# A change to a kernel

A Trainium2 kernel in Tile. Each change is traced through the code before it is run; then its result is given, and at the end why.

## The inputs

From the reference program:

~~~python
kernel_name = 'mk_adaln_ffn_d2_seqx_r8_12a081'
~~~

The reference program's inputs, by name, type and shape:

~~~text
x: float32 [8, 128, 512]
itok_B_2_6: int32 [8]
itok_B_0_23: int32 [8]
L0_cond_W_gate: float32 [1376, 512]
L0_cond_W_up: float32 [1376, 512]
L0_cond_W_down: float32 [512, 1376]
L0_cond_A_gate: float32 [1, 16, 16, 512]
L0_cond_B_gate: float32 [1, 16, 1376, 16]
L0_cond_A_up: float32 [1, 16, 16, 512]
L0_cond_B_up: float32 [1, 16, 1376, 16]
L0_cond_A_down: float32 [1, 16, 16, 1376]
L0_cond_B_down: float32 [1, 16, 512, 16]
L0_ffn_gate_w: float32 [1792, 512]
L0_ffn_gate_su: float32 [1792, 4]
L0_ffn_gate_sv: float32 [4, 512]
L0_ffn_up_w: float32 [1792, 512]
L0_ffn_up_su: float32 [1792, 4]
L0_ffn_up_sv: float32 [4, 512]
L0_ffn_down_w: float32 [512, 1792]
L0_ffn_down_su: float32 [512, 4]
L0_ffn_down_sv: float32 [4, 1792]
L1_cond_W: float32 [512, 512]
L1_cond_b: float32 [512]
L1_cond_lora_As: float32 [32, 512, 16]
L1_cond_lora_Bs: float32 [32, 16, 512]
L1_ffn_gate_q: int32 [1792, 512]
L1_ffn_gate_s: float32 [1792, 4]
L1_ffn_up_q: int32 [1792, 512]
L1_ffn_up_s: float32 [1792, 4]
L1_ffn_down_q: int32 [512, 1792]
L1_ffn_down_s: float32 [512, 14]
~~~

## The kernel

This version passes the check below.

~~~python
from contextlib import ExitStack
import concourse.bass as bass
import concourse.tile as tile
from concourse import mybir
from concourse._compat import with_exitstack
F32 = mybir.dt.float32
F32R = mybir.dt.float32r
I32 = mybir.dt.int32
AF = mybir.ActivationFunctionType
ALU = mybir.AluOpType
P = 128
NB = 8
T = 1024
TB = 512
NTB = T // TB
G = 32
NG = P // G
TG = T // NG
H = 512
KC = H // P
R = 16
F0 = 1376
NF0 = 11
F0P = NF0 * P
FF = 1792
NF = FF // P
RS = 4
CA = 2 * KC + NF0
B_WIDTH = 2 * F0P + H
AHEAD = 3
QBUFS = 10
LAG = 2
@with_exitstack
def kernel_body(
    ctx: ExitStack,
    tc: tile.TileContext,
    xT: bass.AP,
    idx0: bass.AP,
    idx0_rows: bass.AP,
    idx1: bass.AP,
    idx1_rows: bass.AP,
    c_gu: bass.AP,
    c_down: bass.AP,
    c_a: bass.AP,
    c_b: bass.AP,
    f_gu: bass.AP,
    f_down: bass.AP,
    f_s: bass.AP,
    f_si: bass.AP,
    l_w: bass.AP,
    l_b: bass.AP,
    l_a: bass.AP,
    l_bm: bass.AP,
    q_gu: bass.AP,
    s_gu: bass.AP,
    q_down: bass.AP,
    s_down: bass.AP,
    out: bass.AP,
):
    nc = tc.nc
    nc_mm = nc.tensor.matmul
    in_order = tc.keep_in_program_order
    def mm(*args, **kwargs):
        in_order(nc_mm(*args, **kwargs))
    def pool(stack, name: str, side: str, bufs: int = 1):
        return stack.enter_context(
            tc.tile_pool(name=name, side=side, bufs=bufs, reuse_waits="tile")
        )
    const = pool(ctx, "const", "left")
    scales = pool(ctx, "scales", "left", 3)
    left0, right0 = ExitStack(), ExitStack()
    wgu_pool = pool(left0, "wgu", "left", AHEAD + 2)
    wd_pool = pool(right0, "wd", "right", NF)
    f32_banks = ExitStack()
    psum = f32_banks.enter_context(
        tc.tile_pool(name="psum", bufs=8, space=bass.MemoryType.PSUM)
    )
    def bank(name: str):
        return psum.tile([P, TB], F32, tag="bank", name=name)
    def index_tiles(which: str, engine, idx: bass.AP, idx_rows: bass.AP):
        a = const.tile([P, NB], I32, tag=f"a_{which}", name=f"a_{which}")
        engine.dma_start(out=a, in_=idx.to_broadcast([P, NB]))
        b = const.tile([P, 1], I32, tag=f"b_{which}", name=f"b_{which}")
        engine.dma_start(out=b, in_=idx_rows)
        return a, b
    ix0 = index_tiles("0", nc.scalar, idx0, idx0_rows)
    x = [const.tile([P, T], F32, tag=f"x{k}", name=f"x{k}") for k in range(KC)]
    def load_x(engine, k: int, tb: int):
        engine.dma_start(out=x[k][:, bass.ts(tb, TB)], in_=xT[:, k, bass.ts(tb, TB)])
    partition = const.tile([P, NB], I32, tag="partition", name="partition")
    nc.gpsimd.iota(partition, pattern=[[0, NB]], base=0, channel_multiplier=1)
    rank = const.tile([P, 1], I32, tag="rank", name="rank")
    nc.vector.tensor_single_scalar(rank, partition[:, 0:1], R - 1, ALU.bitwise_and)
    def row_indices(which: str, ix):
        rows = []
        for name, of, times, plus in (("a", ix[0], P, partition), ("b", ix[1], R, rank)):
            to = const.tile(
                list(of.shape), I32, tag=f"{name}_rows_{which}", name=f"{name}_rows_{which}"
            )
            in_order(
                nc.vector.scalar_tensor_tensor(to, of, times, plus, op0=ALU.mult, op1=ALU.add)
            )
            rows.append(to)
        return rows
    a0_rows, b0_rows = row_indices("0", ix0)
    row_batch = const.tile([P, 1], I32, tag="row_batch", name="row_batch")
    nc.vector.tensor_single_scalar(row_batch, partition[:, 0:1], R * (NB // NTB - 1), ALU.bitwise_and)
    def batch_mask(layer: int, scale: float):
        m = const.tile([P, NB // NTB], F32, tag=f"mask_{layer}", name=f"mask_{layer}")
        for i in range(NB // NTB):
            nc.vector.tensor_scalar(
                m[:, i : i + 1], row_batch, float(R * i), scale, ALU.is_equal, ALU.mult
            )
        return m
    mask0 = batch_mask(0, 0.5)
    mask1 = batch_mask(1, 2.0)
    def gather_rows(to, table: bass.AP, rows):
        nc.gpsimd.indirect_dma_start(
            out=to, out_offset=None, in_=table,
            in_offset=bass.IndirectOffsetOnAxis(ap=rows, axis=0),
        )
    def gather_a(pool, name: str, table: bass.AP, rows, parts):
        a = [
            into.tile([P, n, NB * R], F32, tag=f"ga{i}_{name}", name=f"ga{i}_{name}")
            for i, (into, n) in enumerate(parts)
        ]
        chunks = sum(n for _, n in parts)
        for b in range(NB):
            one = pool.tile([P, chunks, R], F32, tag=f"ga1_{name}", name=f"ga1_{name}_{b}", bufs=4)
            gather_rows(one.rearrange("p c r -> p (c r)"), table, rows[:, b : b + 1])
            at = 0
            for to, (_, n) in zip(a, parts):
                nc.vector.tensor_copy(to[:, :, bass.ts(b, R)], one[:, at : at + n])
                at += n
        return a
    def gather_b(pool, name: str, table: bass.AP, rows, width: int):
        m = pool.tile([P, width], F32, tag=f"gb_{name}", name=f"gb_{name}")
        gather_rows(m, table, rows)
        return m
    def low_rank(pool, name: str, a, chunks, src, mask, ps=None):
        ps = bank(f"pt_{name}") if ps is None else ps
        for n, c in enumerate(chunks):
            for q in range(NG):
                mm(
                    ps[bass.ts(q, G), :TG], a[:, c, bass.ts(q, G)], src(n, q),
                    start=(n == 0), stop=(n == len(chunks) - 1),
                )
        t = pool.tile([P, TB], F32, tag=f"t_{name}", name=f"t_{name}")
        for pair in range(2):
            nc.vector.tensor_tensor(
                t[:, bass.ts(pair, TG)].rearrange("p (b s) -> p b s", b=2),
                ps[:, :TG].rearrange("p (b s) -> p b s", b=2),
                mask[:, 2 * pair : 2 * pair + 2].unsqueeze(2).to_broadcast([P, 2, TG // 2]),
                ALU.mult,
            )
        return t
    def expand(banks, b, columns, ts, fresh=(), more=()):
        for turn in range(len(banks)):
            for tb in range(NTB):
                i = (turn + tb) % len(banks)
                if banks[i][tb] is None:
                    continue
                rows = bass.ts(tb, P // NTB)
                mm(
                    banks[i][tb], b[rows, columns[i] : columns[i] + P], ts[i][rows, :],
                    start=(i, tb) in fresh, stop=(i, tb) not in more,
                )
    def weight_forms(engine, a11, a12, a21, a22, s1, s2, s4):
        in_order(engine.tensor_tensor(s1, a21, a22, ALU.add))
        engine.tensor_tensor(s2, s1, a11, ALU.subtract)
        engine.tensor_tensor(a21, a11, a21, ALU.subtract)
        engine.tensor_tensor(s4, a12, s2, ALU.subtract)
    def token_forms(pool, name: str, src, pinned: bool):
        first, second = (bass.ts(tb, TB) for tb in range(NTB))
        K2 = KC // 2
        b = {
            "11": [src[k][:, first] for k in range(K2)],
            "12": [src[k][:, second] for k in range(K2)],
            "21": [src[K2 + k][:, first] for k in range(K2)],
            "22": [src[K2 + k][:, second] for k in range(K2)],
        }
        for t, x1, x2 in (
            ("T3", "22", "12"), ("T1", "12", "11"), ("T2", "22", "T1"), ("T4", "21", "T2")
        ):
            b[t] = []
            for k in range(K2):
                to = pool.tile([P, TB], F32, tag=f"{t}{k}", name=f"{t}_{name}{k}")
                made = nc.vector.tensor_tensor(to, b[x1][k], b[x2][k], ALU.subtract)
                if pinned:
                    in_order(made)
                b[t].append(to)
        return b
    def product(ps, a, b, start: bool, stop: bool):
        for n, (w, src) in enumerate(zip(a, b)):
            mm(ps, w, src, start=start and n == 0, stop=stop and n == len(b) - 1)
    ready = {}
    def load_c(f: int):
        wgu = wgu_pool.tile([P, 2, KC, P], F32, tag="wgu", name=f"wgu_c{f}")
        if f == 0:
            for s in range(2):
                nc.sync.dma_start(out=wgu[:, s], in_=c_gu[f, :, s])
        else:
            nc.sync.dma_start(out=wgu, in_=c_gu[f])
        wd = wd_pool.tile([P, H], F32, tag="wd", name=f"wd_c{f}")
        ready["c", f] = wgu, wd
    def load_c_down(f: int):
        nc.sync.dma_start(out=ready["c", f][1], in_=c_down[f])
    def gate_up_forms(layer: str, f: int, engine):
        wgu, wd = ready[layer, f][:2]
        s = wgu_pool.tile([P, 3, KC // 2, P], F32, tag="s", name=f"s_{layer}{f}")
        k1, k2 = slice(0, KC // 2), slice(KC // 2, KC)
        g, u = wgu[:, 0], wgu[:, 1]
        weight_forms(engine, g[:, k1], g[:, k2], u[:, k1], u[:, k2], *(s[:, i] for i in range(3)))
        a = {
            1: g[:, k1], 2: g[:, k2], 7: u[:, k1], 4: u[:, k2],
            5: s[:, 0], 6: s[:, 1], 3: s[:, 2],
        }
        ready[layer, f] = {i: [w[:, k] for k in range(KC // 2)] for i, w in a.items()}, wd
    def finish_c(f: int):
        gate_up_forms("c", f, nc.vector if f < 2 else nc.gpsimd)
    fs = const.tile([P, 3, H], F32, tag="fs", name="fs")
    def load_f(f: int):
        wgu = wgu_pool.tile([P, 2, KC, P], F32, tag="wgu", name=f"wgu_f{f}")
        nc.sync.dma_start(out=wgu, in_=f_gu[f])
        wd = wd_pool.tile([P, H], F32, tag="wd", name=f"wd_f{f}")
        nc.sync.dma_start(out=wd, in_=f_down[f])
        si = scales.tile([P, 3, P], F32, tag="si", name=f"si_{f}")
        for s in range(3):
            nc.sync.dma_start(out=si[s * G : s * G + RS, s], in_=f_si[f, :, s])
        ready["f", f] = wgu, wd, si
    def finish_f(f: int):
        wgu, wd, si = ready["f", f]
        pw = [bank(f"pw_{f}_{s}") for s in range(3)]
        for k in range(KC):
            for s in range(3):
                rows, ks = slice(s * G, s * G + RS), bass.ts(k, P)
                sv, su = fs[rows, s, ks], si[rows, s, :]
                mm(pw[s][:, ks], *((su, sv) if s == 2 else (sv, su)), start=True, stop=True)
        for s in range(2):
            nc.vector.tensor_tensor(
                wgu[:, s].rearrange("p k f -> p (k f)"),
                wgu[:, s].rearrange("p k f -> p (k f)"), pw[s], ALU.mult,
            )
        nc.vector.tensor_tensor(wd, wd, pw[2], ALU.mult)
        gate_up_forms("f", f, nc.gpsimd)
    units = [("c", f) for f in range(NF0)] + [("f", f) for f in range(NF)]
    load = {"c": load_c, "f": load_f}
    finish = {"c": finish_c, "f": finish_f}
    def prepare(layer: str, f: int):
        n = units.index((layer, f))
        for ahead, do in ((AHEAD, load), (AHEAD - 1, finish)):
            if n + ahead < len(units):
                which, at = units[n + ahead]
                do[which](at)
    acts = {}
    def gate_up(act_pool, temps, layer: str, f: int, b, adapters=None, first=False, last=False):
        a = ready[layer, f][0]
        mul = (nc.vector if last else nc.gpsimd).tensor_tensor
        def temp(what: str):
            return temps.tile([P, TB], F32, tag=what, name=f"{what}_{layer}{f}", bufs=2)
        def new(i: int):
            return bank(f"p{i}_{layer}{f}")
        act = [act_pool.tile([P, TB], F32, tag="act", name=f"act_{layer}{f}_{tb}") for tb in range(2)]
        add = nc.vector.tensor_tensor
        done = adapters is None
        p1, u, v = temp("p1"), temp("u"), temp("v")
        ps = {}
        def of(i: int, src: str, stop: bool = True):
            ps[i] = new(i)
            product(ps[i], a[i], b[src], True, stop)
            return ps[i]
        nc.scalar.copy(p1, of(1, "11"))
        if first:
            of(3, "22", done)
            of(2, "21", done)
        add(u, of(6, "T2"), p1, ALU.add)
        add(v, of(7, "T3"), u, ALU.add)
        add(act[1], of(5, "T1"), v, ALU.add)
        add(u, ps[5], u, ALU.add)
        if not first:
            of(3, "22", done)
            of(2, "21", done)
        of(4, "T4", done)
        x2, x3, x4 = ps[2], ps[3], ps[4]
        if adapters is not None:
            x8 = new(8)
            adapters([[x2, x3], [x4, x8]], {(1, 1)})
        add(p1, x2, p1, ALU.add)
        nc.scalar.activation(p1, p1, AF.Silu)
        add(act[0], x4, v, ALU.add)
        mul(act[0], act[0], p1, ALU.mult)
        add(u, x3, u, ALU.add)
        nc.scalar.activation(u, u, AF.Silu)
        if adapters is not None:
            add(act[1], x8, act[1], ALU.add)
        mul(act[1], act[1], u, ALU.mult)
        for tb in range(NTB):
            acts[f, tb] = act[tb]
    def down(pool, layer: str, n: int, to, plus: bool, begin=None, adapters=None):
        pairs = n // 2
        K2 = KC // 2
        blocks = {"11": 0, "12": 1, "21": 2, "22": 3}
        b = {
            w: [acts[2 * j + i // 2, i % 2] for j in range(pairs)] for w, i in blocks.items()
        }
        a = {i: [] for i in range(1, 8)}
        for j in range(pairs):
            wd = [ready[layer, 2 * j + i][1] for i in range(2)]
            s = pool.tile([P, 3, H // 2], F32, tag=f"ds{j}", name=f"ds_{layer}{j}")
            halves = [w[:, bass.ts(i, H // 2)] for i in range(2) for w in wd]
            weight_forms(nc.gpsimd, *halves, *(s[:, i] for i in range(3)))
            for i, w in zip((1, 2, 7, 4, 5, 6, 3), (*halves, *(s[:, i] for i in range(3)))):
                a[i].append([w[:, bass.ts(m, P)] for m in range(K2)])
        def form(t: str, x1: str, x2: str, place):
            b[t] = []
            for j in range(pairs):
                out_ = place(j)
                (nc.vector if j % 2 else nc.gpsimd).tensor_tensor(
                    out_, b[x1][j], b[x2][j], ALU.subtract
                )
                b[t].append(out_)
        def at(o: int, tb: int):
            return to[o][:, bass.ts(tb, TB)]
        banks = {}
        def sums(i: int, m: int, src: str, into=None, start=True, single=None, stop=True):
            ps = banks[i, m] = bank(f"d{i}_{layer}{m}") if into is None else into
            alone = single is not None and n % 2
            product(
                ps, [w[m] for w in a[i]], b[src], start, stop and not alone,
            )
            if alone:
                leftover(ps, m, *single, False, stop)
            return ps
        def leftover(ps, m: int, row: int, tb: int, start: bool, stop: bool):
            wd = ready[layer, n - 1][1]
            mm(ps, wd[:, bass.ts(m + 2 * row, P)], acts[n - 1, tb], start=start, stop=stop)
        def plus_bank(o: int, tb: int, ps):
            nc.vector.tensor_tensor(at(o, tb), ps, at(o, tb), ALU.add)
        def temp(what: str, m: int):
            return pool.tile([P, TB], F32, tag=f"{what}{m}", name=f"{what}_{layer}{m}")
        u = [temp("du", m) for m in range(2)]
        v = [temp("dv", m) for m in range(2)]
        more = adapters is not None
        form("T3", "22", "12", lambda j: pool.tile([P, TB], F32, tag=f"dt{j}", name=f"dt_{layer}{j}"))
        for m in range(2):
            nc.scalar.copy(u[m], sums(1, m, "11"))
            if plus:
                nc.gpsimd.tensor_tensor(at(m, 0), at(m, 0), u[m], ALU.add)
        if begin is not None:
            begin()
        form("T1", "12", "11", lambda j: b["12"][j])
        for m in range(2):
            ps = sums(2, m, "21", None, True, (0, 0), not more)
            if more:
                extra = bank(f"d8_{layer}{m}")
                leftover(extra, m, 1, 1, True, False)
                adapters(m, [[ps, None], [None, extra]])
                nc.scalar.copy(at(m + 2, 1), extra)
            nc.vector.tensor_tensor(at(m, 0), ps, at(m, 0) if plus else u[m], ALU.add)
        for m in range(2):
            ps = sums(3, m, "22", None, True, (0, 1), not more)
            if more:
                banks[4, m] = bank(f"d4_{layer}{m}")
                adapters(m, [[None, ps], [banks[4, m], None]], {(1, 0)}, {(1, 0)})
            if plus:
                plus_bank(m, 1, ps)
            else:
                nc.scalar.copy(at(m, 1), ps)
        form("T2", "22", "T1", lambda j: b["22"][j])
        form("T4", "21", "T2", lambda j: b["21"][j])
        for m in range(2):
            ps = sums(7, m, "T3")
            nc.scalar.copy(v[m], ps)
            if plus:
                nc.gpsimd.tensor_tensor(at(m + 2, 0), at(m + 2, 0), v[m], ALU.add)
            nc.gpsimd.tensor_tensor(at(m + 2, 1), at(m + 2, 1), v[m], ALU.add)
        for m in range(2):
            ps = sums(5, m, "T1")
            plus_bank(m, 1, ps)
            plus_bank(m + 2, 1, ps)
        for m in range(2):
            ps = sums(6, m, "T2")
            nc.vector.tensor_tensor(u[m], ps, u[m], ALU.add)
            for o in (m, m + 2):
                nc.vector.tensor_tensor(at(o, 1), at(o, 1), u[m], ALU.add)
            nc.vector.tensor_tensor(at(m + 2, 0), at(m + 2, 0) if plus else v[m], u[m], ALU.add)
        for m in range(2):
            ps = sums(4, m, "T4", banks.get((4, m)), not more, (1, 0))
            plus_bank(m + 2, 0, ps)
    with ExitStack() as c_layer:
        act_c = pool(c_layer, "act_c", "right", 2 * NF0)
        l0 = pool(c_layer, "l0", "right")
        xf, top = ExitStack(), ExitStack()
        x_forms = pool(xf, "x_forms", "left")
        temps = pool(top, "temps_c", "right")
        load_x(nc.scalar, 0, 0)
        load_c(0)
        for k in range(1, KC):
            load_x(nc.scalar, k, 0)
        for k in reversed(range(KC)):
            load_x(nc.sync, k, 1)
        finish_c(0)
        b_x = token_forms(x_forms, "x", x, True)
        a0, a0_down = gather_a(temps, "0", c_a, a0_rows, [(temps, 2 * KC), (l0, NF0)])
        b0 = gather_b(temps, "0", c_b, b0_rows, B_WIDTH)
        b0_down = l0.tile([P, H], F32, tag="b0_down", name="b0_down")
        nc.vector.tensor_copy(b0_down, b0[:, 2 * F0P :])
        a1_rows, b1_rows = row_indices("1", index_tiles("1", nc.sync, idx1, idx1_rows))
        load_c(1)
        load_c_down(0)
        for s in range(3):
            nc.sync.dma_start(out=fs[s * G : s * G + RS, s], in_=f_s[:, s])
        load_c(2)
        finish_c(1)
        t0 = []
        def gate_up_adapters(f: int):
            def add(banks, fresh):
                if not t0:
                    t0.extend(
                        low_rank(
                            temps, name, a0, range(i * KC, (i + 1) * KC),
                            lambda k, q: x[k][:, bass.ts(q, TG)], mask0,
                        )
                        for i, name in enumerate(("g", "u"))
                    )
                expand(banks, b0, [s * F0P + f * P for s in range(2)], t0, fresh)
            return add
        for f in range(NF0):
            prepare("c", f)
            if f:
                load_c_down(f)
            gate_up(act_c, temps, "c", f, b_x, gate_up_adapters(f), f == 0, f == NF0 - 1)
        top.close()
        xf.close()
        h_pool = pool(left0, "h", "left")
        h = [h_pool.tile([P, T], F32, tag=f"h{k}", name=f"h{k}") for k in range(KC)]
        td = []
        def down_low_rank():
            td.append(
                low_rank(
                    l0, "d", a0_down, range(NF0),
                    lambda f, q: acts[f, q // 2][:, bass.ts(q % 2, TG)], mask0,
                )
            )
        def down_adapters(m: int, banks, fresh=(), more=()):
            expand(banks, b0_down, [m * P, (m + 2) * P], [td[0], td[0]], fresh, more)
        with ExitStack() as top:
            down(pool(top, "down_c", "right"), "c", NF0, h, False, down_low_rank, down_adapters)
    f_layer = ExitStack()
    act_f = pool(f_layer, "act_f", "right", 2 * NF)
    with ExitStack() as top:
        temps = pool(top, "temps_f", "right")
        b_h = token_forms(temps, "h", h, False)
        for f in range(NF):
            prepare("f", f)
            gate_up(act_f, temps, "f", f, b_h, last=f == NF - 1)
    left0.close()
    early = pool(ctx, "early", "left")
    def scales_by_feature():
        one = early.tile([P, P], F32, tag="one", name="one")
        nc.gpsimd.memset(one, 1.0)
        for sign in (1, -1):
            nc.gpsimd.affine_select(
                out=one, in_=one, pattern=[[-sign, P]], compare_op=ALU.is_ge,
                fill=0.0, base=0, channel_multiplier=sign,
            )
        g_rows = early.tile([NF * 2 * KC, P], F32, tag="g_rows", name="g_rows")
        nc.sync.dma_start(out=g_rows, in_=s_gu.rearrange("f (c p) -> (f c) p", p=P))
        d_rows = early.tile([NF, KC, P], F32, tag="d_rows", name="d_rows")
        nc.sync.dma_start(out=d_rows, in_=s_down.rearrange("f (k p) -> f k p", p=P))
        ps = bank("scales")
        n = NF * 2 * KC
        mm(ps[:, :n], g_rows, one[:n, :n], start=True, stop=True)
        sg = early.tile([P, NF, 2, KC], F32, tag="sg", name="sg")
        nc.vector.tensor_copy(sg.rearrange("p f s k -> p (f s k)"), ps[:, :n])
        ps = bank("scales_down")
        for o in range(KC):
            mm(
                ps[:, bass.ts(o, NF)], d_rows[:, o, :], one[:NF, :NF], start=True, stop=True
            )
        sd = early.tile([P, KC, NF], F32, tag="sd", name="sd")
        nc.vector.tensor_copy(sd.rearrange("p o f -> p (o f)"), ps[:, : KC * NF])
        return sg, sd
    lw = early.tile([P, KC, H], F32, tag="lw", name="lw")
    nc.sync.dma_start(out=lw, in_=l_w)
    lb = early.tile([P, KC], F32, tag="lb", name="lb")
    nc.sync.dma_start(out=lb, in_=l_b)
    b1 = gather_b(early, "1", l_bm, b1_rows, H)
    (a1,) = gather_a(early, "1", l_a, a1_rows, [(early, KC)])
    last_scales = []
    with ExitStack() as top:
        down(
            pool(top, "down_f", "right"), "f", NF, x, True,
            lambda: last_scales.extend(scales_by_feature()),
        )
    sg, sd = last_scales
    f_layer.close()
    right0.close()
    l1 = ctx.enter_context(tc.tile_pool(name="l1", side="right", bufs=1, reuse_waits="tile"))
    def load_q(f: int):
        wgu = l1.tile([P, 2, KC, P], F32R, tag="wgu_q", name=f"wgu_q{f}", bufs=QBUFS)
        nc.gpsimd.dma_start(out=wgu, in_=q_gu[f])
        wd = l1.tile([P, H], F32R, tag="wd_q", name=f"wd_q{f}", bufs=QBUFS)
        nc.gpsimd.dma_start(out=wd, in_=q_down[f])
        ready["q", f] = wgu, wd
    for f in range(QBUFS):
        load_q(f)
    f32_banks.close()
    in_pairs = ExitStack()
    pairs = in_pairs.enter_context(
        tc.tile_pool(name="pairs", bufs=4, space=bass.MemoryType.PSUM, reuse_waits="tile")
    )
    def pair(name: str):
        return pairs.tile([P, NTB, TB], F32, tag="pair", name=name)
    whole, halves = slice(0, T), [bass.ts(tb, TB) for tb in range(NTB)]
    parts = [
        [l1.tile([P, T], F32R, tag=f"{which}{k}", name=f"h_{which}{k}") for k in range(KC)]
        for which in ("hi", "lo")
    ]
    l_sums = {}
    def l_main(o: int, tb: int):
        if o not in l_sums:
            l_sums[o] = pair(f"l_{o}")
        for k in range(KC):
            in_order(
                nc.tensor.matmul(
                    l_sums[o][:, tb], lw[:, k, bass.ts(o, P)], x[k][:, bass.ts(tb, TB)],
                    start=(k == 0), stop=False,
                )
            )
    def l_finish(o: int):
        expand([[l_sums[o][:, tb] for tb in range(NTB)]], b1, [o * P], [tl])
        for tb, at in enumerate(halves):
            hi, lo = (part[o][:, at] for part in parts)
            ps, plus = l_sums[o][:, tb], lb[:, o : o + 1]
            nc.scalar.activation(hi, ps, AF.Identity, bias=plus)
            nc.vector.scalar_tensor_tensor(
                lo, ps, plus, hi.bitcast(F32), op0=ALU.add, op1=ALU.subtract
            )
    for o in range(2):
        l_main(o, 1)
    tl = low_rank(
        early, "l", a1, range(KC), lambda k, q: x[k][:, bass.ts(q, TG)], mask1, pair("pt_l")[:, 0]
    )
    for o in range(2):
        l_main(o, 0)
        l_finish(o)
    for o in range(2, KC):
        for tb in range(NTB):
            l_main(o, tb)
        l_finish(o)
    sums = {}
    def summed(ps, w, src, at):
        for n, part in enumerate(src):
            in_order(
                nc.tensor.matmul(ps, w, part[:, at], start=(n == 0), stop=(n == len(src) - 1))
            )
    def scaled(to, ps, scale, plus=None):
        if plus is None:
            in_order(nc.scalar.activation(to, ps, AF.Identity, scale=scale))
        else:
            in_order(
                nc.vector.scalar_tensor_tensor(
                    to, ps, scale, plus, op0=ALU.mult, op1=ALU.add
                )
            )
    def added(to, a, b, op):
        in_order(nc.gpsimd.tensor_tensor(to, a, b, op))
    def unit_tile(what: str, f: int, bufs: int, dtype=F32):
        return l1.tile([P, T], dtype, tag=what, name=f"{what}_{f}", bufs=bufs)
    def gate_or_up(f: int, s: int, k: int, at=whole, into=None):
        on_act = k == 0 or (s == 0 and k == 2)
        if on_act and (f, s, k) not in sums:
            sums[f, s, k] = unit_tile(f"sum{s}{k}", f, 2)
        to = sums[f, s, k - k % 2 if s == 0 else 0][:, at]
        w, src = ready["q", f][0][:, s, k, :], [part[k] for part in parts]
        if into is None:
            both = pair(f"gu{s}_q{f}_{k}")
            for tb in range(NTB):
                summed(both[:, tb], w, src, halves[tb])
            ps = both.rearrange("p b s -> p (b s)")
        else:
            summed(into, w, src, at)
            ps = into
        scaled(to, ps, sg[:, f, s, k : k + 1], None if on_act else to)
    def gate_added(f: int, at=whole):
        added(sums[f, 0, 0][:, at], sums[f, 0, 0][:, at], sums[f, 0, 2][:, at], ALU.add)
    def down_group(f: int, o: int, on_act=False, at=whole, into=None):
        w, src, scale = ready["q", f][1][:, bass.ts(o, P)], acts["q", f], sd[:, o, f : f + 1]
        if into is None:
            both = pair(f"d_q{f}_{o}")
            for tb in range(NTB):
                summed(both[:, tb], w, src, halves[tb])
            ps = both.rearrange("p b s -> p (b s)")
        else:
            summed(into, w, src, at)
            ps = into
        to = x[o][:, at]
        if on_act:
            if (f, o) not in ys:
                ys[f, o] = unit_tile("y", f"{f}_{o}", 2)
            scaled(ys[f, o][:, at], ps, scale)
        else:
            scaled(to, ps, scale, to)
    ys = {}
    def y_added(f: int, o: int, at=whole):
        added(x[o][:, at], x[o][:, at], ys[f, o][:, at], ALU.add)
    def silu(f: int, at=whole):
        if ("sil", f) not in sums:
            sums["sil", f] = unit_tile("sil_q", f, 2)
        in_order(nc.scalar.activation(sums["sil", f][:, at], sums[f, 0, 0][:, at], AF.Silu))
    def gated_q(f: int, at=whole):
        if ("q", f) not in acts:
            acts["q", f] = [unit_tile(f"act_{w}", f, 3, F32R) for w in ("hi", "lo")]
        up = sums[f, 1, 0][:, at]
        added(up, up, sums["sil", f][:, at], ALU.mult)
    def first_bits(f: int, at=whole):
        in_order(nc.scalar.copy(acts["q", f][0][:, at], sums[f, 1, 0][:, at]))
    def rest(f: int, at=whole):
        hi, lo = acts["q", f]
        added(lo[:, at], sums[f, 1, 0][:, at], hi[:, at].bitcast(F32), ALU.subtract)
    for f in range(NF - 1):
        d = f - LAG
        if d > 0 and d - 1 + QBUFS < NF:
            load_q(d - 1 + QBUFS)
        gate_or_up(f, 0, 0)
        gate_or_up(f, 0, 1)
        if f:
            gated_q(f - 1)
        if d >= 0:
            down_group(d, 0)
        gate_or_up(f, 0, 2)
        if f:
            first_bits(f - 1)
            rest(f - 1)
        gate_or_up(f, 0, 3)
        gate_added(f)
        if d >= 0:
            down_group(d, 1)
        for k in range(3):
            gate_or_up(f, 1, k)
        if d >= 0:
            down_group(d, 3, True)
            y_added(d, 3)
        silu(f)
        gate_or_up(f, 1, 3)
        if d >= 0:
            down_group(d, 2)
    in_pairs.close()
    last = ctx.enter_context(
        tc.tile_pool(name="last", bufs=8, space=bass.MemoryType.PSUM, reuse_waits="tile")
    )
    def single(name: str):
        return last.tile([P, TB], F32, tag="bank", name=name)
    def down_halves(f: int, o: int, on_act: bool):
        for tb, at in enumerate(halves):
            down_group(f, o, on_act, at, single(f"d_q{f}_{o}_{tb}"))
    def y_halves_added(f: int, o: int):
        for at in halves:
            y_added(f, o, at)
    f = NF - 1
    for tb, at in enumerate(halves):
        d = f - LAG + tb
        for s in range(2):
            for k in range(KC):
                gate_or_up(f, s, k, at, single(f"gu{s}_q{f}_{tb}_{k}"))
                if (s, k) == (0, 1):
                    if tb == 0:
                        gated_q(f - 1)
                        first_bits(f - 1)
                        rest(f - 1)
                    else:
                        first_bits(f, halves[0])
                        rest(f, halves[0])
                        down_halves(d, 1, True)
                        y_halves_added(d, 1)
                if (s, k) == (0, 3):
                    gate_added(f, at)
                if tb == 0 and k % 2 == 1:
                    o = 2 * s + k // 2
                    down_halves(d, o, o == 1)
                    if o == 1:
                        y_halves_added(d, o)
                if (s, k) == (1, 0):
                    silu(f, at)
        gated_q(f, at)
    down_halves(d, 3, True)
    first_bits(f, at)
    rest(f, at)
    y_halves_added(d, 3)
    down_halves(d, 0, False)
    down_halves(d, 2, False)
    for tb, at in enumerate(halves):
        for o in range(KC):
            on_act = tb == 0 and o % 2 == 1
            down_group(f, o, on_act, at, single(f"d_q{f}_{o}_{tb}"))
            if on_act:
                y_added(f, o, at)
            nc.sync.dma_start(out=out[:, o, at], in_=x[o][:, at])
def _layouts(inputs):
    import numpy as np
    a = {k: np.asarray(v) for k, v in inputs.items()}
    def padded(w, axis):
        grow = [(0, 0)] * w.ndim
        grow[axis] = (0, F0P - F0)
        return np.pad(w, grow)
    def gate_up(g, u):
        w = np.stack([g, u]).reshape(2, -1, P, KC, P)
        return w.transpose(1, 4, 0, 3, 2)
    def chunked_a(w):
        s, r, n = w.shape
        return w.reshape(s, r, n // P, P).transpose(0, 3, 2, 1)
    c = "L0_cond_"
    c_a = np.concatenate(
        [
            chunked_a(a[c + "A_gate"][0]),
            chunked_a(a[c + "A_up"][0]),
            chunked_a(padded(a[c + "A_down"][0], 2)),
        ],
        axis=2,
    )
    c_b = np.concatenate(
        [
            padded(a[c + "B_gate"][0].transpose(0, 2, 1), 2),
            padded(a[c + "B_up"][0].transpose(0, 2, 1), 2),
            a[c + "B_down"][0].transpose(0, 2, 1),
        ],
        axis=2,
    )
    f = "L0_ffn_"
    f_si = np.stack(
        [
            a[f + "gate_su"].reshape(NF, P, RS).transpose(0, 2, 1),
            a[f + "up_su"].reshape(NF, P, RS).transpose(0, 2, 1),
            a[f + "down_sv"].reshape(RS, NF, P).transpose(1, 0, 2),
        ],
        axis=2,
    )
    i = "L1_ffn_"
    s_gu = np.stack([a[i + "gate_s"], a[i + "up_s"]]).reshape(2, NF, P, KC)
    l_a = a["L1_cond_lora_As"].reshape(-1, KC, P, R).transpose(0, 2, 1, 3)
    laid = {
        "xT": a["x"].reshape(T, KC, P).transpose(2, 1, 0),
        "idx0": a["itok_B_2_6"].reshape(1, NB),
        "idx0_rows": np.repeat(a["itok_B_2_6"], R).reshape(P, 1),
        "idx1": a["itok_B_0_23"].reshape(1, NB),
        "idx1_rows": np.repeat(a["itok_B_0_23"], R).reshape(P, 1),
        "c_gu": gate_up(padded(a[c + "W_gate"], 0), padded(a[c + "W_up"], 0)),
        "c_down": padded(a[c + "W_down"], 1).T.reshape(NF0, P, H),
        "c_a": c_a.reshape(-1, CA * R),
        "c_b": c_b.reshape(-1, 2 * F0P + H),
        "f_gu": gate_up(a[f + "gate_w"], a[f + "up_w"]),
        "f_down": a[f + "down_w"].T.reshape(NF, P, H),
        "f_s": np.stack([a[f + "gate_sv"], a[f + "up_sv"], a[f + "down_su"].T], axis=1),
        "f_si": f_si,
        "l_w": a["L1_cond_W"].reshape(H, KC, P).transpose(2, 1, 0),
        "l_b": a["L1_cond_b"].reshape(KC, P).T,
        "l_a": l_a.reshape(-1, KC * R),
        "l_bm": a["L1_cond_lora_Bs"].reshape(-1, H),
        "q_gu": gate_up(a[i + "gate_q"], a[i + "up_q"]),
        "s_gu": s_gu.transpose(1, 0, 3, 2).reshape(NF, 2 * KC * P),
        "q_down": a[i + "down_q"].T.reshape(NF, P, H),
        "s_down": a[i + "down_s"].T,
    }
    return {k: np.ascontiguousarray(v) for k, v in laid.items()}
def kernel(**inputs):
    import numpy as np
    import concourse.bacc as bacc
    from concourse.bass_utils import run_bass_kernel_spmd
    nc = bacc.Bacc("TRN2", target_bir_lowering=False, num_devices=1)
    arrays, args = {}, []
    for name, v in _layouts(inputs).items():
        arrays[f"in_{name}_dram"] = v
        args.append(
            nc.dram_tensor(
                f"in_{name}_dram", v.shape, mybir.dt.from_np(v.dtype), kind="ExternalInput"
            ).ap()
        )
    args.append(nc.dram_tensor("out_0_dram", (P, KC, T), F32, kind="ExternalOutput").ap())
    with tile.TileContext(nc) as tc:
        kernel_body(tc, *args)
    r = run_bass_kernel_spmd(nc, [arrays], core_ids=[0])
    got = r.results[0]["out_0_dram"]
    return np.ascontiguousarray(got.transpose(2, 1, 0)).reshape(NB, T // NB, H)
~~~

## The check

Each version is built for the chip and then run in the instruction-level simulator with its race detector on. The run must end, and the outputs must be finite and agree with the reference within bounds. A version can fail by a data race, a semaphore race, a deadlock, NaN or inf, wrong values, a read of memory that it has not written, or a refusal by the build. The simulator fills memory that was never written with NaN and refuses most reads of bytes that still belong to an earlier tile. Tile gives a tile its slot at its first write; tiles of one tag take their slots in the order in which the code first writes them, while other ready work may be reordered; a deadlock over slots is found when the kernel is built.

## Change 1, to the kernel above

~~~diff
--- before.py
+++ after.py
@@ -114,6 +114,13 @@
         return m
     mask0 = batch_mask(0, 0.5)
     mask1 = batch_mask(1, 2.0)
+    pair_batch = const.tile([P, 1], I32, tag="pair_batch", name="pair_batch")
+    nc.vector.tensor_single_scalar(pair_batch, partition[:, 0:1], G - R, ALU.bitwise_and)
+    mask4 = const.tile([P, 2], F32, tag="mask4", name="mask4")
+    for i in range(2):
+        nc.vector.tensor_scalar(
+            mask4[:, i : i + 1], pair_batch, float(R * i), 0.5, ALU.is_equal, ALU.mult
+        )
     def gather_rows(to, table: bass.AP, rows):
         nc.gpsimd.indirect_dma_start(
             out=to, out_offset=None, in_=table,
@@ -253,7 +260,9 @@
                 which, at = units[n + ahead]
                 do[which](at)
     acts = {}
-    def gate_up(act_pool, temps, layer: str, f: int, b, adapters=None, first=False, last=False):
+    def gate_up(
+        act_pool, temps, layer: str, f: int, b, adapters=None, first=False, last=False, between=None
+    ):
         a = ready[layer, f][0]
         mul = (nc.vector if last else nc.gpsimd).tensor_tensor
         def temp(what: str):
@@ -277,26 +286,30 @@
         add(v, of(7, "T3"), u, ALU.add)
         add(act[1], of(5, "T1"), v, ALU.add)
         add(u, ps[5], u, ALU.add)
+        if between is not None:
+            between()
         if not first:
             of(3, "22", done)
             of(2, "21", done)
         of(4, "T4", done)
         x2, x3, x4 = ps[2], ps[3], ps[4]
-        if adapters is not None:
-            x8 = new(8)
-            adapters([[x2, x3], [x4, x8]], {(1, 1)})
-        add(p1, x2, p1, ALU.add)
-        nc.scalar.activation(p1, p1, AF.Silu)
-        add(act[0], x4, v, ALU.add)
-        mul(act[0], act[0], p1, ALU.mult)
-        add(u, x3, u, ALU.add)
-        nc.scalar.activation(u, u, AF.Silu)
-        if adapters is not None:
-            add(act[1], x8, act[1], ALU.add)
-        mul(act[1], act[1], u, ALU.mult)
+        def finish():
+            if adapters is not None:
+                x8 = new(8)
+                adapters([[x2, x3], [x4, x8]], {(1, 1)})
+            add(p1, x2, p1, ALU.add)
+            nc.scalar.activation(p1, p1, AF.Silu)
+            add(act[0], x4, v, ALU.add)
+            mul(act[0], act[0], p1, ALU.mult)
+            add(u, x3, u, ALU.add)
+            nc.scalar.activation(u, u, AF.Silu)
+            if adapters is not None:
+                add(act[1], x8, act[1], ALU.add)
+            mul(act[1], act[1], u, ALU.mult)
         for tb in range(NTB):
             acts[f, tb] = act[tb]
-    def down(pool, layer: str, n: int, to, plus: bool, begin=None, adapters=None):
+        return finish
+    def down(pool, layer: str, n: int, to, plus: bool, hooks, adapters=None):
         pairs = n // 2
         K2 = KC // 2
         blocks = {"11": 0, "12": 1, "21": 2, "22": 3}
@@ -334,6 +347,9 @@
         def leftover(ps, m: int, row: int, tb: int, start: bool, stop: bool):
             wd = ready[layer, n - 1][1]
             mm(ps, wd[:, bass.ts(m + 2 * row, P)], acts[n - 1, tb], start=start, stop=stop)
+        def hook(i: int):
+            if i in hooks:
+                hooks[i]()
         def plus_bank(o: int, tb: int, ps):
             nc.vector.tensor_tensor(at(o, tb), ps, at(o, tb), ALU.add)
         def temp(what: str, m: int):
@@ -346,8 +362,7 @@
             nc.scalar.copy(u[m], sums(1, m, "11"))
             if plus:
                 nc.gpsimd.tensor_tensor(at(m, 0), at(m, 0), u[m], ALU.add)
-        if begin is not None:
-            begin()
+        hook(1)
         form("T1", "12", "11", lambda j: b["12"][j])
         for m in range(2):
             ps = sums(2, m, "21", None, True, (0, 0), not more)
@@ -378,6 +393,7 @@
             ps = sums(5, m, "T1")
             plus_bank(m, 1, ps)
             plus_bank(m + 2, 1, ps)
+        hook(5)
         for m in range(2):
             ps = sums(6, m, "T2")
             nc.vector.tensor_tensor(u[m], ps, u[m], ALU.add)
@@ -401,8 +417,8 @@
             load_x(nc.sync, k, 1)
         finish_c(0)
         b_x = token_forms(x_forms, "x", x, True)
+        b0 = gather_b(temps, "0", c_b, b0_rows, B_WIDTH)
         a0, a0_down = gather_a(temps, "0", c_a, a0_rows, [(temps, 2 * KC), (l0, NF0)])
-        b0 = gather_b(temps, "0", c_b, b0_rows, B_WIDTH)
         b0_down = l0.tile([P, H], F32, tag="b0_down", name="b0_down")
         nc.vector.tensor_copy(b0_down, b0[:, 2 * F0P :])
         a1_rows, b1_rows = row_indices("1", index_tiles("1", nc.sync, idx1, idx1_rows))
@@ -413,23 +429,65 @@
         load_c(2)
         finish_c(1)
         t0 = []
+        b_rows4 = temps.tile([P, 2, F0P], F32, tag="b_rows4", name="b_rows4")
+        def rows4(tb: int, s: int):
+            return bass.ts(NTB * tb + s, G)
+        def arrange_b():
+            for q in range(NG):
+                for s in range(2):
+                    nc.sync.dma_start(
+                        out=b_rows4[rows4(q // 2, s), q % 2],
+                        in_=b0[bass.ts(q, G), bass.ts(s, F0P)],
+                    )
+        def gate_up_low_rank():
+            ps = bank("pt_gu")
+            for q2 in range(2):
+                for k in range(KC):
+                    for tb in range(NTB):
+                        for s in range(2):
+                            q = 2 * tb + q2
+                            mm(
+                                ps[rows4(tb, s), bass.ts(q2, TG)],
+                                a0[:, s * KC + k, bass.ts(q, G)], x[k][:, bass.ts(q, TG)],
+                                start=(k == 0), stop=(k == KC - 1),
+                            )
+            t = temps.tile([P, TB], F32, tag="t_gu", name="t_gu")
+            nc.vector.tensor_tensor(
+                t.rearrange("p (q b s) -> p q b s", q=2, b=2),
+                ps.rearrange("p (q b s) -> p q b s", q=2, b=2),
+                mask4.unsqueeze(1).unsqueeze(3).to_broadcast([P, 2, 2, TG // 2]), ALU.mult,
+            )
+            t0.append(t)
         def gate_up_adapters(f: int):
             def add(banks, fresh):
-                if not t0:
-                    t0.extend(
-                        low_rank(
-                            temps, name, a0, range(i * KC, (i + 1) * KC),
-                            lambda k, q: x[k][:, bass.ts(q, TG)], mask0,
-                        )
-                        for i, name in enumerate(("g", "u"))
-                    )
-                expand(banks, b0, [s * F0P + f * P for s in range(2)], t0, fresh)
+                for q2 in range(2):
+                    for tb in range(NTB):
+                        for s in range(2):
+                            rows = rows4(tb, s)
+                            mm(
+                                banks[s][tb][:, bass.ts(q2, TG)],
+                                b_rows4[rows, q2, bass.ts(f, P)], t0[0][rows, bass.ts(q2, TG)],
+                                start=(s, tb) in fresh, stop=(s, tb) in fresh or q2 == 1,
+                            )
             return add
+        first_unit = None
+        def finish_first():
+            gate_up_low_rank()
+            first_unit()
         for f in range(NF0):
             prepare("c", f)
             if f:
                 load_c_down(f)
-            gate_up(act_c, temps, "c", f, b_x, gate_up_adapters(f), f == 0, f == NF0 - 1)
+            else:
+                arrange_b()
+            finishing = gate_up(
+                act_c, temps, "c", f, b_x, gate_up_adapters(f), f == 0, f == NF0 - 1,
+                finish_first if f == 1 else None,
+            )
+            if f:
+                finishing()
+            else:
+                first_unit = finishing
         top.close()
         xf.close()
         h_pool = pool(left0, "h", "left")
@@ -445,7 +503,7 @@
         def down_adapters(m: int, banks, fresh=(), more=()):
             expand(banks, b0_down, [m * P, (m + 2) * P], [td[0], td[0]], fresh, more)
         with ExitStack() as top:
-            down(pool(top, "down_c", "right"), "c", NF0, h, False, down_low_rank, down_adapters)
+            down(pool(top, "down_c", "right"), "c", NF0, h, False, {1: down_low_rank}, down_adapters)
     f_layer = ExitStack()
     act_f = pool(f_layer, "act_f", "right", 2 * NF)
     with ExitStack() as top:
@@ -453,47 +511,41 @@
         b_h = token_forms(temps, "h", h, False)
         for f in range(NF):
             prepare("f", f)
-            gate_up(act_f, temps, "f", f, b_h, last=f == NF - 1)
+            gate_up(act_f, temps, "f", f, b_h, last=f == NF - 1)()
     left0.close()
     early = pool(ctx, "early", "left")
-    def scales_by_feature():
-        one = early.tile([P, P], F32, tag="one", name="one")
-        nc.gpsimd.memset(one, 1.0)
-        for sign in (1, -1):
+    one = early.tile([P, P], F32, tag="one", name="one")
+    in_order(nc.gpsimd.memset(one, 1.0))
+    for sign in (1, -1):
+        in_order(
             nc.gpsimd.affine_select(
                 out=one, in_=one, pattern=[[-sign, P]], compare_op=ALU.is_ge,
                 fill=0.0, base=0, channel_multiplier=sign,
             )
-        g_rows = early.tile([NF * 2 * KC, P], F32, tag="g_rows", name="g_rows")
-        nc.sync.dma_start(out=g_rows, in_=s_gu.rearrange("f (c p) -> (f c) p", p=P))
-        d_rows = early.tile([NF, KC, P], F32, tag="d_rows", name="d_rows")
-        nc.sync.dma_start(out=d_rows, in_=s_down.rearrange("f (k p) -> f k p", p=P))
+        )
+    g_rows = early.tile([NF * 2 * KC, P], F32, tag="g_rows", name="g_rows")
+    nc.sync.dma_start(out=g_rows, in_=s_gu.rearrange("f (c p) -> (f c) p", p=P))
+    d_rows = early.tile([NF, KC, P], F32, tag="d_rows", name="d_rows")
+    nc.sync.dma_start(out=d_rows, in_=s_down.rearrange("f (k p) -> f k p", p=P))
+    sg = early.tile([P, NF, 2, KC], F32, tag="sg", name="sg")
+    sd = early.tile([P, KC, NF], F32, tag="sd", name="sd")
+    def turn_scales():
         ps = bank("scales")
         n = NF * 2 * KC
         mm(ps[:, :n], g_rows, one[:n, :n], start=True, stop=True)
-        sg = early.tile([P, NF, 2, KC], F32, tag="sg", name="sg")
         nc.vector.tensor_copy(sg.rearrange("p f s k -> p (f s k)"), ps[:, :n])
         ps = bank("scales_down")
         for o in range(KC):
-            mm(
-                ps[:, bass.ts(o, NF)], d_rows[:, o, :], one[:NF, :NF], start=True, stop=True
-            )
-        sd = early.tile([P, KC, NF], F32, tag="sd", name="sd")
+            mm(ps[:, bass.ts(o, NF)], d_rows[:, o, :], one[:NF, :NF], start=True, stop=True)
         nc.vector.tensor_copy(sd.rearrange("p o f -> p (o f)"), ps[:, : KC * NF])
-        return sg, sd
     lw = early.tile([P, KC, H], F32, tag="lw", name="lw")
     nc.sync.dma_start(out=lw, in_=l_w)
     lb = early.tile([P, KC], F32, tag="lb", name="lb")
     nc.sync.dma_start(out=lb, in_=l_b)
     b1 = gather_b(early, "1", l_bm, b1_rows, H)
     (a1,) = gather_a(early, "1", l_a, a1_rows, [(early, KC)])
-    last_scales = []
     with ExitStack() as top:
-        down(
-            pool(top, "down_f", "right"), "f", NF, x, True,
-            lambda: last_scales.extend(scales_by_feature()),
-        )
-    sg, sd = last_scales
+        down(pool(top, "down_f", "right"), "f", NF, x, True, {5: turn_scales})
     f_layer.close()
     right0.close()
     l1 = ctx.enter_context(tc.tile_pool(name="l1", side="right", bufs=1, reuse_waits="tile"))
~~~

### Trace

1. The hunks in order.
- New `pair_batch` and `mask4` [128, 2] in `const`.
- `gate_up` gains `between`; its tail becomes the closure `finish`; touches tags `p1`, `u`, `v` (bufs 2), `act`, `bank` (bufs 8).
- `down` takes `hooks`, called as `hook(1)` and `hook(5)`.
- The `b0` gather moves before the `a0` gather.
- New `b_rows4` [128, 2, 1408] in `temps`, eight SBUF-to-SBUF DMAs, `gate_up_low_rank` (bank `pt_gu`, tile `t_gu`), new adapter matmuls; unit 0 finishes inside unit 1.
- `down_c` and the f-layer call are adapted.
- `one`, `g_rows`, `d_rows`, `sg`, `sd` are hoisted; `turn_scales` runs at `hook(5)`.

2. `mask4`. `G - R` = 16, so `pair_batch` is 0 or 16 within each 32 partitions. In `ps`, rows `rows4(tb, s)` hold columns q*32.. of `a0`, the batches 2q and 2q+1. Token group q covers 256 tokens, the same two batches. The view `(q b s)` keeps row half b for token half b, scale 0.5 as in `mask0`. The values agree.

3. Bank slots. Unit 0 (`first`) writes p1, p3, p2, p6, p7, p5, p4; p1, p6, p7, p5 are read at once, while p2, p3, p4 stay until `finish`: 3 held. Unit 1 writes p1, p6, p7, p5, each released by VectorE or ScalarE reads that need nothing deferred. Then `pt_gu` and x8 of unit 0. Even with none of unit 1 released the count is 3+4+1 = 8, and x8 takes a slot freed by unit 1's `nc.scalar.copy(p1, ...)`. No cycle. Tags `p1`, `u`, `v` have two units alive against `bufs=2`; unit 2 comes after both finishes.

4. `pt_gu` flags. For q2=0, k=0, four matmuls with `start=True` write quadrants 0..3, each with 32 output partitions. The Trainium skill, PSUM — Partial Sum Buffer, states that a starting matmul clears the written-bits of the whole bank in the quadrants it writes, leaves the data alone, and that groups in different quadrants are independent. q2=0 ends at k=3 before q2=1 starts, `mm` keeps program order, so columns 0:256 keep finished sums. All 512 columns of all 128 partitions are written before the masked read. All these matmuls contract over 128 rows, one row tile.

5. Adapter flags. Banks x2, x3, x4 are not fresh: `start=False` adds onto bits set by their own products; other banks' starts do not touch them. x8 is `(1, 1)`: q2=0 writes 0:256 with start and stop, q2=1 writes 256:512 with start and stop; the second clear keeps the first half's data. Values: bank [s][tb], columns q2, needs B rows of group q = 2tb+q2, part s. `arrange_b` puts `b0[ts(q, G), ts(s, F0P)]` at `b_rows4[rows4(q // 2, s), q % 2]`, which matches; with f=10 the columns end at 1408. All four row groups and both q%2 are written.

6. Row tiles into banks. Is one bank written from two row tiles? Within the adapter loop, (tb, s) = (0,0), (0,1), (1,0), (1,1) use rows 0, 32, 64, 96 and banks x2, x4, x3, x8: one bank per row tile, and q2=1 repeats the same row tile on the same bank. Both operands start at the same partition `rows`. The preceding instruction is different: `of(4, "T4", done)` is a full 128-row product into x4, and the second adapter matmul writes x4 from rows 32:64. A full-height matmul occupies every row group, including 32:64, so these two are not disjoint row tiles. The Trainium skill, TensorE: Matmul & The Clock Gate, states that matmuls start and end in program order and that concurrency comes from distinct row groups; its tiling at 0/32/64/96 with K=32 is listed as legal. The first adapter matmul (rows 0:32, x2) itself overlaps the full product in rows, so the second cannot run beside it. After the adapters the next matmul is `of(3)` or unit f+1's p1 into a newly slotted bank, which waits on a release by readers.

7. SBUF during the c layer, per partition, KiB. `const`: x 16, `fs` 6, small tiles under 1. `scales` 3×1.5 = 4.5, perhaps padded to 6. `wgu` 5×4 + `s` 5×3 = 35. `wd` 14×2 = 28. `act_c` 22×2 = 44. `l0`: `a0_down` 5.5, `b0_down` 2, `t_d` 2 = 9.5. `x_forms` 8×2 = 16. `temps` before: `ga0` 4, `ga1` 4×1216 B = 4.75, `gb` 13, `t_g`+`t_u` 4, p1/u/v 12 = 37.75. Sum before: 23+4.5+35+28+44+9.5+16+37.75 = 197.75. The change adds 11 for `b_rows4`, drops 4, adds 2: 206.75. The Trainium skill, SBUF — State Buffer, gives about 208 KiB usable, so the sum goes into bytes.

8. Bytes. const large: 16384+6144 = 22528. const small, at 32 B a tile: layer-index tiles 2×(32+32+32+32) = 256, `partition`, `rank`, `row_batch`, two masks 160, new `pair_batch`, `mask4` 64: 480. scales 4608. wgu 20480+15360 = 35840. wd 28672. act_c 45056. l0 5632+2048+2048 = 9728. x_forms 16384. temps: 4096+4864+13312+11264+2048+12288 = 47872. Running: 22528, 23008, 27616, 63456, 92128, 137184, 146912, 163296, 211168. The limit of about 212,800 B leaves about 1,600 B. The step 7 figure overcounted `const` by half a KiB; the byte total is 206.2 KiB. It fits with 32 B padding; how the builder pads the 15 small tiles, and its exact limit, is not printed. With 128 B padding the small tiles grow by about 1440 B and `ga1` by 256 B, giving 212864.

9. `b_rows4` and `t0`. `arrange_b()` is traced at f=0 after the `b0` gather, so the DMAs depend on it. `t0[0]` is appended in `gate_up_low_rank` before `first_unit()` runs the first adapter. `acts[f, tb]` is set at trace time, and its readers come after all finishes. `top.close()` follows the last `finishing()`.

10. The pinned `one` instructions. `in_order(memset)` lands on GpSimd after the pinned `s1` add of the last `gate_up_forms` and before those of `down_f`. Its slot in `early` reuses left space of `wgu`, released once the f-layer products end. Those need only `finish_f(13)` forms, earlier in the chain, and no instruction of `down_f`. No cycle forms.

11. `turn_scales` at `hook(5)` takes two banks, after `sums(5)` banks read by `plus_bank`; `more` is false, so no d4 bank is held. `sg` and `sd` are fully written (112 and 56 columns) before the q layer and before `f32_banks.close()`. `down_c` has no key 5, so its hook is empty.

12. Weighing. No certain fault appears. The narrowest margin is SBUF, 211168 against about 212,800 B, a possible refusal. The riskiest new access is the four-row-tile adapter write, closed by `banks[s][tb]` pairing one bank with each `rows4(tb, s)`. The version is expected to pass.

Verdict before the run: it passes the check (chance of passing: 66 in 100).

### Result

The version passed the check.

## Why change 1 passed

A near version failed with a data race:

~~~text
PsumBankConflict: PSUM bank conflict (core 0): PE WRITE(p4_c0_255) and the earlier PE WRITE(p4_c0_255) both use PSUM bank 2, partitions 0-31, and nothing orders them: the earlier instruction is PE instruction #56 and engine PE is only synchronized with PE instructions through #54. PSUM collision: two Tensor Engine matmuls from different row tiles (stationary operands at SBUF partitions 32 and 0, tiling mode 32x128) write the same PSUM bank quadrant (partitions 0-127 and 0-127) without ordering. The PE array runs different row tiles of one tiling mode concurrently; on trn2 this is NRT error 1004 (PSUM_COLLISION) at 4 or more fp32 columns per matmul and silently wrong sums at 1-2 columns.
[cut]
~~~

From that version to this one (the hunks that bear on the fault; 8 others are left out):

~~~diff
--- before.py
+++ after.py
@@ -146,22 +153,23 @@
                     start=(n == 0), stop=(n == len(chunks) - 1),
                 )
-        t = pool.tile([P, TG], F32, tag=f"t_{name}", name=f"t_{name}")
-        nc.vector.tensor_tensor(
-            t.rearrange("p (b s) -> p b s", b=2),
-            ps[:, :TG].rearrange("p (b s) -> p b s", b=2),
-            mask.unsqueeze(2).to_broadcast([P, 2, TG // 2]),
-            ALU.mult,
-        )
+        t = pool.tile([P, TB], F32, tag=f"t_{name}", name=f"t_{name}")
+        for pair in range(2):
+            nc.vector.tensor_tensor(
+                t[:, bass.ts(pair, TG)].rearrange("p (b s) -> p b s", b=2),
+                ps[:, :TG].rearrange("p (b s) -> p b s", b=2),
+                mask[:, 2 * pair : 2 * pair + 2].unsqueeze(2).to_broadcast([P, 2, TG // 2]),
+                ALU.mult,
+            )
         return t
-    def expand(banks, b, columns, ts, fresh=()):
-        for turn in range(NTB):
-            for q in range(NG):
-                i, tb = (turn + q) % NTB, q // NTB
-                if i >= len(banks) or banks[i][tb] is None:
+    def expand(banks, b, columns, ts, fresh=(), more=()):
+        for turn in range(len(banks)):
+            for tb in range(NTB):
+                i = (turn + tb) % len(banks)
+                if banks[i][tb] is None:
                     continue
-                rows = bass.ts(q, G)
+                rows = bass.ts(tb, P // NTB)
                 mm(
-                    banks[i][tb][:, bass.ts(q % NTB, TG)], b[rows, columns[i] : columns[i] + P],
-                    ts[i][rows, :], start=(i, tb) in fresh, stop=True,
+                    banks[i][tb], b[rows, columns[i] : columns[i] + P], ts[i][rows, :],
+                    start=(i, tb) in fresh, stop=(i, tb) not in more,
                 )
     def weight_forms(engine, a11, a12, a21, a22, s1, s2, s4):
@@ -420,16 +430,45 @@
         finish_c(1)
         t0 = []
+        b_rows4 = temps.tile([P, 2, F0P], F32, tag="b_rows4", name="b_rows4")
+        def rows4(tb: int, s: int):
+            return bass.ts(NTB * tb + s, G)
+        def arrange_b():
+            for q in range(NG):
+                for s in range(2):
+                    nc.sync.dma_start(
+                        out=b_rows4[rows4(q // 2, s), q % 2],
+                        in_=b0[bass.ts(q, G), bass.ts(s, F0P)],
+                    )
         def gate_up_low_rank():
-            for i, name in enumerate(("g", "u")):
-                t0.append(
-                    low_rank(
-                        temps, name, a0, range(i * KC, (i + 1) * KC),
-                        lambda k, q: x[k][:, bass.ts(q, TG)], mask0,
-                    )
-                )
+            ps = bank("pt_gu")
+            for q2 in range(2):
+                for k in range(KC):
+                    for tb in range(NTB):
+                        for s in range(2):
+                            q = 2 * tb + q2
+                            mm(
+                                ps[rows4(tb, s), bass.ts(q2, TG)],
+                                a0[:, s * KC + k, bass.ts(q, G)], x[k][:, bass.ts(q, TG)],
+                                start=(k == 0), stop=(k == KC - 1),
+                            )
+            t = temps.tile([P, TB], F32, tag="t_gu", name="t_gu")
+            nc.vector.tensor_tensor(
+                t.rearrange("p (q b s) -> p q b s", q=2, b=2),
+                ps.rearrange("p (q b s) -> p q b s", q=2, b=2),
+                mask4.unsqueeze(1).unsqueeze(3).to_broadcast([P, 2, 2, TG // 2]), ALU.mult,
+            )
+            t0.append(t)
         def gate_up_adapters(f: int):
-            return lambda banks, fresh: expand(
-                banks, b0, [s * F0P + f * P for s in range(2)], t0, fresh
-            )
+            def add(banks, fresh):
+                for q2 in range(2):
+                    for tb in range(NTB):
+                        for s in range(2):
+                            rows = rows4(tb, s)
+                            mm(
+                                banks[s][tb][:, bass.ts(q2, TG)],
+                                b_rows4[rows, q2, bass.ts(f, P)], t0[0][rows, bass.ts(q2, TG)],
+                                start=(s, tb) in fresh, stop=(s, tb) in fresh or q2 == 1,
+                            )
+            return add
         first_unit = None
         def finish_first():
@@ -440,4 +479,6 @@
             if f:
                 load_c_down(f)
+            else:
+                arrange_b()
             finishing = gate_up(
                 act_c, temps, "c", f, b_x, gate_up_adapters(f), f == 0, f == NF0 - 1,
~~~

The rule comes from the Trainium skill, PSUM — Partial Sum Buffer, and the message repeats it: two row tiles of one tiling mode must not write one bank quadrant without ordering. The adapter matmuls run four 32-row tiles at once and are the exposed place.

In the near version, `expand` used `i, tb = (turn + q) % NTB, q // NTB` with `rows = bass.ts(q, G)`. For `[[x2, x3], [x4, x8]]`, turn 0 with q=1 wrote x4 from partition 32, and turn 1 with q=0 wrote x4 from partition 0. That is likely the pair reported on `p4_c0_255`, "partitions 32 and 0". The two writes hit different columns, which does not prevent a collision in one bank quadrant.

In this version, `rows = rows4(tb, s)` and `banks[s][tb]` depend on the same (s, tb), and `q2` only selects columns. So the adapter matmuls always write x2, x4, x3 and x8 from rows 0, 32, 64 and 96. `arrange_b` and `gate_up_low_rank` place both operands in those rows. The remaining `expand` ties `rows = bass.ts(tb, P // NTB)` to `banks[i][tb]` in the same way. The chip was not run.

The trace in hindsight. Step 6 decided it, by pairing each bank with one row tile. Two of its statements are false. "The preceding instruction" is `of(4, "T4", done)` only for units 1 to 10; for unit 0 it is the `pt_gu` matmuls. "The next matmul is `of(3)` or unit f+1's p1" misses `finish_f` after units 8 and 9 and `sums(1, ...)` after unit 10; these also write new banks. Its "cannot run beside it" is an inference; the simulator raised no conflict there. Step 8's 211168 B recounts correctly but guessed the padding and the limit; the build accepted it. Step 10 rested on the unprinted behaviour of `keep_in_program_order`; no deadlock arose.

To carry over. When a change splits matmuls into 32-row tiles, list the bank and the operand start partition for every loop trip, and check that no bank quadrant is written from two row tiles of one tiling mode without ordering, even where the columns differ.
